# A change to a kernel

A Trainium2 kernel in Tile. Each change is traced through the code before it is run; then its result is given, and at the end why.

## The inputs

From the reference program:

~~~python
kernel_name = 'mk_cond_resid_d1_seqx_r2_324d77'
_drawn_inputs = setup_inputs
def setup_inputs(seed: int=0):
    np.random.seed(seed)
    _w = jnp.asarray
    def _rec_inputs():
        import jax
        import jax.numpy as jnp
        _rk = jax.random.key(seed)
        x = 7.22e-05 + 1 * jax.random.normal(jax.random.fold_in(_rk, 1), (16, 512, 1024), jnp.float32)
        _lenS = 512 - jax.random.randint(jax.random.fold_in(_rk, 7), (16,), 0, max(1, 512 // 4) + 1, jnp.int32)
        _lenS2 = 512 - jax.random.randint(jax.random.fold_in(_rk, 8), (16,), 0, max(1, 512 // 4) + 1, jnp.int32)
        cond_2048 = jax.random.bernoulli(jax.random.fold_in(_rk, 11), 0.5063, (16, 1024)).astype(jnp.float32)
        return (x, cond_2048)
    x, cond_2048 = _rec_inputs()
    def _L0_cond_setup():
        import jax, jax.numpy as jnp
        import numpy as np
        NH = 8
        NEG = -1e+30
        key = jax.random.key(seed)
        k1, k2, k3, k4 = jax.random.split(key, 4)
        B, D, T = (4, 512, 1024)
        x = jax.random.normal(k1, (B, D, T), dtype=jnp.float32)
        mask = jax.random.randint(k2, (B, T), 0, 2).astype(jnp.float32)
        lim = float(np.sqrt(6.0 / (D + D)))
        Wq = jax.random.uniform(k3, (D, D), dtype=jnp.float32, minval=-lim, maxval=lim)
        Wo = jax.random.uniform(k4, (D, D), dtype=jnp.float32, minval=-lim, maxval=lim)
        return {'x': x, 'mask': mask, 'Wq': Wq, 'Wo': Wo}
    _L0_cond_all = _L0_cond_setup()
    _L0_cond_in = {k: v for k, v in _L0_cond_all.items() if k in ('Wq', 'Wo')}
    del _L0_cond_all
    return {'x': x, 'cond_2048': cond_2048, 'L0_cond_Wq': _L0_cond_in['Wq'], 'L0_cond_Wo': _L0_cond_in['Wo']}
def setup_inputs(seed=0):
    import zlib
    import numpy as np
    out = dict(_drawn_inputs(seed))
    spreads = {}
    factors = {}
    for name, (base, spread) in spreads.items():
        noise = np.random.default_rng([zlib.crc32(name.encode()), seed]).standard_normal(out[name].shape)
        drawn = base * np.exp(spread * noise) if base else spread * noise
        out[name] = jnp.asarray(drawn.astype(out[name].dtype))
    for name, factor in factors.items():
        out[name] = (out[name] * factor).astype(out[name].dtype)
    return out
~~~

## The kernel

This version passes the check below. Parts that the changes do not touch are left out, as marked.

~~~python
from contextlib import ExitStack, contextmanager
import numpy as np
import concourse.bacc as bacc
import concourse.bass as bass
import concourse.tile as tile
from concourse import mybir
from concourse.bass_utils import run_bass_kernel_spmd
from concourse.masks import make_identity
F32 = mybir.dt.float32
F32R = mybir.dt.float32r
F16 = mybir.dt.float16
I32 = mybir.dt.int32
AF = mybir.ActivationFunctionType
ALU = mybir.AluOpType
AX = mybir.AxisListType
PS = bass.MemoryType.PSUM
P = 128
D = 512
T = 1024
H = 8
DK = 64
NP = H // 2
DC = D // P
TB = T // P
SCALE = 0.125
NEG = -1.0e30
C = 544
CT = C - 512
CH = C // 2
CQ = C + 2
CM = C
HG = H // 2
CI = T - 512 - 3 * P - CT
NB = TB + 1
NMIN = 384
MMAX = 60.0
MMIN = 2.0 ** -13
SX = 256.0
SW = 4096.0
XMAX = 32768.0
WMAX = 16384.0
HPO = 300
class Fast:
    def __init__(self, ctx, tc, x, x_nat, mask_t, wq_t, wo_t, out):
# ... lines 45 to 47 left out
        pool = lambda name, bufs, **k: ctx.enter_context(tc.tile_pool(name=name, bufs=bufs, **k))
# ... lines 49 to 54 left out
        self.st = {}
        self.scatters = []
        self.exp, self.pool = [], []
        self.paced, self.beat = False, None
        self.urgent, self.spare = [], []
        self.soon = []
# ... lines 61 to 63 left out
    def sb(self, shape, dt, tag, bufs=1):
        return self.one.tile(shape, dt, tag=tag, bufs=bufs, name=tag)
    def pm(self, shape):
        return self.ps_m.tile(shape, F32, tag="m", name="pm")
    def setup(self, mask_t):
        nc, const = self.nc, self.const
        B = self.B
        fixed = self.fixed = lambda name, shape, dt=F32: const.tile(shape, dt, name=name)
# ... lines 72 to 79 left out
        def iota(name, shape, pattern, base=0, mult=0, dt=F32):
            t = fixed(name, shape, dt)
            nc.gpsimd.iota(t, pattern=pattern, base=base, channel_multiplier=mult,
                           allow_small_or_imprecise_dtypes=True)
            return t
# ... lines 85 to 98 left out
    def setup2(self):
        nc, fixed = self.nc, self.fixed
        self.quad = fixed("quad", [P, HG])
        nc.vector.tensor_reduce(self.quad, self.ident.rearrange("p (r t) -> p r t", r=HG), AX.X, ALU.add)
        self.xh = fixed("xh", [P, DC, CQ], F16)
        self.xl = fixed("xl", [P, DC, CQ], F16)
# ... lines 105 to 111 left out
        self.par = fixed("par", [P, 2])
        nc.vector.tensor_tensor(self.par, self.quad[:, 0:2], self.quad[:, 2:4], ALU.add)
    def load(self, name, c, half=None, after=None):
        if name not in self.w:
            self.w[name] = tuple(self.fixed("w" + name + k, [P, DC, D], F16) for k in "hl")
        cols = slice(0, D) if half is None else slice(half * D // 2, (half + 1) * D // 2)
        raw = self.sb([P, D], F32, "xa", 13)[:, cols]
        self.once(self.nc.sync.dma_start(out=raw, in_=self.src[name][c * P:(c + 1) * P, cols]), after)
        self.raw[name, c, half] = raw, cols
    def split(self, name, c, half=None):
        nc = self.nc
        raw, cols = self.raw[name, c, half]
        hi, lo = (w[:, c, cols] for w in self.w[name])
        nc.scalar.activation(hi, raw, AF.Copy, scale=SW)
        nc.vector.scalar_tensor_tensor(lo, raw, SW, hi, ALU.mult, ALU.subtract)
    def slots(self, b0, b1):
        nc = self.nc
        B = b1 - b0
        NC = B * TB
# ... lines 131 to 136 left out
        pr = self.pm([P, B, TB])
        nc.tensor.matmul(pr, lhsT=self.tri, rhs=mh, start=True, stop=False)
        for s in range(1, TB):
            nc.tensor.matmul(pr[:, :, s:], lhsT=self.on16, rhs=mh[:, :, :TB - s], start=False, stop=(s == TB - 1))
        pn = self.pm([P, B])
        for j in range(TB):
# ... lines 143 to 145 left out
        nc.vector.tensor_tensor(base, self.tok.unsqueeze(1).broadcast_to([P, B, TB]), pr, ALU.subtract)
        nc.vector.tensor_tensor(base, base, n.unsqueeze(2).broadcast_to([P, B, TB]), ALU.add)
        slot = self.sb([P, NC], F32, "sc", 3)
        s3 = slot.rearrange("p (b j) -> p b j", j=TB)
        nc.vector.tensor_tensor(s3, pr, base, ALU.subtract)
        nc.vector.tensor_tensor(s3, s3, mb, ALU.mult)
        nc.vector.tensor_tensor(s3, s3, base, ALU.add)
        far = self.sb([P, NC], F32, "tmp", 2)
        nc.vector.tensor_scalar(far, slot, float(C), float(5 * P - C), ALU.is_ge, ALU.mult)
        nc.vector.tensor_tensor(slot, slot, far, ALU.add)
        ge = self.sb([P, NC, NB - 1], F16, "c", 3)
        nc.vector.tensor_tensor(ge, slot.unsqueeze(2).broadcast_to([P, NC, NB - 1]),
                                self.kk.unsqueeze(1).broadcast_to([P, NC, NB - 1]), ALU.is_ge)
        hi = self.sb([P, NC], F32, "tmp", 2)
        nc.vector.tensor_reduce(hi, ge, AX.X, ALU.add)
        nc.vector.scalar_tensor_tensor(self.lo[:, bs].rearrange("p b j -> p (b j)"), hi, -float(P), slot, ALU.mult, ALU.add)
        oh = self.sb([P, NC, NB], F16, "c", 3)
        nc.vector.tensor_tensor(oh, hi.unsqueeze(2).broadcast_to([P, NC, NB]),
# ... lines 164 to 167 left out
    def facts(self, b0, b1):
        nc = self.nc
        B = b1 - b0
        bs = slice(b0, b1)
        n, ok = self.n[:, bs], self.ok[:, bs]
        nc.vector.tensor_tensor(self.hit[:, bs], self.slot5.unsqueeze(1).broadcast_to([P, B, 5]),
                                n.unsqueeze(2).broadcast_to([P, B, 5]), ALU.is_lt)
        nc.vector.tensor_scalar(self.npad[:, bs], n, -1.0, float(C), ALU.mult, ALU.add)
        t = self.sb([P, B], F32, "sc", 3)
        nc.vector.tensor_scalar(ok, n, float(NMIN), None, ALU.is_ge)
# ... lines 178 to 182 left out
        e = self.sb([P, B], F32, "sc", 3)
        nc.vector.tensor_reduce(e, mb, AX.X, ALU.add)
        eh = self.sb([P, B], F16, "tmp", 2)
        nc.vector.tensor_copy(eh, e)
# ... lines 187 to 190 left out
    def index(self, b):
# ... lines 192 to 200 left out
        s["idx"] = self.sb([P, NB], I32, "idx", 7)
        i = s["at"] = nc.vector.tensor_scalar(s["idx"], pi, float(b * T), None, ALU.add).ins
        with self.behind(i):
            group = self.group[b]
# ... lines 205 to 213 left out
    def behind(self, *ins):
        with ExitStack() as st:
            for i in ins:
                st.enter_context(self.tc.issue_after(i))
            yield
    def once(self, dma, after):
        if after is not None:
            self.tc.add_manual_dep(dma.ins, after.name,
                                   mybir.DependencyInfo(mybir.DependencyClass.Sync, mybir.DependencyReason.DATA),
                                   reason="other transfers come first")
    def warm(self, n):
        t = self.ps_av.tile([P, P], F32, tag="av", name="warm")
        with self.behind(self.pe):
            for _ in range(n):
                self.nc.tensor.matmul(t, lhsT=self.on16, rhs=self.on16, start=True, stop=True)
    def post(self, transfer, before=None, urgent=True):
        if self.paced:
            (self.urgent if urgent else self.spare).append([before, transfer])
        else:
            if before:
                before()
            transfer()
    def later(self, f):
        if self.paced:
            self.soon.append(f)
        else:
            f()
    def issue(self):
        line = self.urgent or self.spare
        if line:
            before, transfer = line.pop(0)
            if before:
                before()
            transfer()
        if self.spare and self.spare[0][0]:
            self.spare[0][0]()
            self.spare[0][0] = None
    def rows(self, idx, tile):
        n = idx.shape[0]
        with self.behind(*self.pool):
            dma = self.nc.gpsimd.indirect_dma_start(out=tile[:n], out_offset=None, in_=self.x,
                                                    in_offset=bass.IndirectOffsetOnAxis(ap=idx, axis=0))
        self.once(dma, self.beat)
        self.pool = [dma.ins]
        return tile
    def gather(self, b, j):
        self.post(lambda: self.gather_now(b, j))
    def gather_now(self, b, j):
        s = self.st[b]
        if j < 4:
            s["xa"].append(self.rows(s["idx"][:, j:j + 1], self.sb([P, D], F32, "xa", 13)))
        else:
            s["xt"] = self.rows(s["idx"][:CT, 4:5], self.sb([P, D], F32, "xt"))
    def start(self, b):
        s = self.st[b] = {"xa": [], "xx": [], "v": [], "c": [], "nm": [], "corr": [], "xm": []}
        s["ms2"] = self.sb([P, 2 * DC], F32, "ms2", 2)
    def load_half(self, b, k, after=None):
        c, h = k // 2, k % 2
        t = self.sb([P, T // 2], F32, *((("xm", 2), ("ub", 3), ("xi", 4), ("xi", 4))[k // 2 if b < 2 else 0]))
        self.once(self.nc.sync.dma_start(out=t, in_=self.x_nat[b, c * P:(c + 1) * P, h * T // 2:(h + 1) * T // 2]), after)
        self.st[b]["xm"].append(t)
    def sum_half(self, b, k):
        s = self.st[b]
        with self.behind(*self.exp):
            self.nc.scalar.activation(s["xm"][k], s["xm"][k], AF.Copy, accum_out=s["ms2"][:, k:k + 1])
    def load_all(self, b, c):
        t = self.sb([P, T], F32, "xm", 2)
        self.nc.sync.dma_start(out=t, in_=self.x_nat[b, c * P:(c + 1) * P, :])
        self.st[b]["xm"].append(t)
    def xsplit(self, dst, src, scaled=False):
        nc = self.nc
        with self.tc.high_priority(offset=HPO):
            if scaled:
                nc.vector.tensor_copy(self.xh[dst], src)
                self.xs = nc.vector.tensor_tensor(self.xl[dst], src, self.xh[dst], ALU.subtract).ins
            else:
                nc.scalar.activation(self.xh[dst], src, AF.Copy, scale=SX)
                self.xs = nc.vector.scalar_tensor_tensor(self.xl[dst], src, SX, self.xh[dst], ALU.mult, ALU.subtract).ins
    def range_x(self, b, c):
        nc, s = self.nc, self.st[b]
        if c == 0:
            s["top4"] = self.sb([P, DC], F32, "top4", 2)
        nc.vector.tensor_reduce(s["top4"][:, c:c + 1], self.xh[:, c, :CM + 1], AX.X, ALU.max, apply_absolute_value=True)
        if c == DC - 1:
            nc.vector.tensor_reduce(self.big[:, b:b + 1], s["top4"], AX.X, ALU.max)
    def range_w(self, name):
        wh = self.w[name][0]
        k = self.B + "qo".index(name)
        self.nc.vector.tensor_reduce(self.big[:, k:k + 1], wh, AX.XY, ALU.max, apply_absolute_value=True)
    def ranges(self):
        nc, B = self.nc, self.B
        ok = self.sb([P, B + 2], F16, "okr")
        nc.vector.tensor_scalar(ok[:, :B], self.big[:, :B], XMAX, None, ALU.is_le)
        nc.vector.tensor_scalar(ok[:, B:], self.big[:, B:], WMAX, None, ALU.is_le)
        pe = self.pm([P, B + 2])
        nc.tensor.matmul(pe, lhsT=self.on16, rhs=ok, start=True, stop=True)
        least = self.sb([P, 1], F32, "okl")
        nc.vector.tensor_reduce(least, pe, AX.X, ALU.min)
        nc.vector.tensor_scalar(least, least, float(P), None, ALU.is_equal)
        nc.vector.tensor_scalar(self.ok, self.ok, least, None, ALU.mult)
    def xt(self, b, k):
        nc, s = self.nc, self.st[b]
        n = P if k < 4 else CT
        x = s["xa"][k] if k < 4 else s["xt"]
        if b == 0:
            pt = self.ps_s.tile([P, 2, D], F32, tag="s", name="pss")[:, 0, :DC * n].rearrange("p (c n) -> p c n", c=DC)
        else:
            pt = self.pm([P, DC, n])
        for c in range(DC):
            self.pe = nc.tensor.transpose(pt[:, c, :], x[:n, c * P:(c + 1) * P], self.ident[:n, :n]).ins
        self.last_xt = self.pe
        self.xsplit((slice(None), slice(None), slice(k * P, k * P + n)), pt)
        self.last_xs = self.xs
        if k == 4:
            ms = self.sb([P, DC], F32, "ms", 2)
            m = s["ms2"].rearrange("p (c h) -> p c h", h=2)
            if b < 2:
                with self.behind(s["at"]):
                    nc.vector.tensor_tensor(ms, m[:, :, 0], m[:, :, 1], ALU.add)
            nc.vector.tensor_scalar(ms, ms if b < 2 else s["ms2"][:, :DC], SX / T, None, ALU.mult)
            self.xsplit((slice(None), slice(None), CM), ms, True)
    def query(self, b, e, g):
# ... lines 336 to 342 left out
        for c in range(DC):
            for w, xx in ((wh, self.xh), (wh, self.xl), (wl, self.xh)):
                self.beat = nc.tensor.matmul(pq, lhsT=w[:, c, e * P:(e + 1) * P], rhs=xx[:, c, cols],
                                             start=(k == 0), stop=(k == 3 * DC - 1)).ins
                k += 1
# ... lines 348 to 351 left out
    def qsplit(self, b, e):
# ... lines 353 to 359 left out
        def spread():
            lo, up = slice(0, DK), slice(DK, P)
            nc.sync.dma_start(out=xx[lo, 0:2, :], in_=hl[lo, 0:2, :])
            nc.sync.dma_start(out=xx[up, 0:2, :], in_=hl[lo, 1:3, :])
            nc.sync.dma_start(out=xx[lo, 2:4, :], in_=hl[up, 0:2, :])
            nc.sync.dma_start(out=xx[up, 2:4, :], in_=hl[up, 1:3, :])
        self.later(spread)
        s["xx"].append(xx)
    def squares(self, v, dst, act=False, first=False):
        nc = self.nc
        sq = self.sb([P, H, DK], F32, "tmp", 2)[:, :v.shape[1]]
        if act:
            i = nc.scalar.activation(sq, v, AF.Square).ins
            if first:
                self.exp = [i]
        else:
            nc.vector.tensor_tensor(sq, v, v, ALU.mult)
        nc.vector.tensor_reduce(dst, sq, AX.X, ALU.add)
    def value(self, b, e):
        nc, s = self.nc, self.st[b]
        if e == 0:
            s["sd"] = self.sb([P, DC, H], F32, "sd")
        pv = self.pm([P, 4, P])
        for k in range(4):
            nc.tensor.transpose(pv[:, k, :], s["q"][:, e, k * P:(k + 1) * P], self.ident)
        v = self.sb([P, 4, P], F32, "v", 6)
        nc.scalar.copy(v, pv)
        s["v"].append(v)
        self.squares(v.rearrange("p k (h d) -> p (k h) d", h=2), s["sd"][:, e, :], e < 2 if b == 0 else e == 0, b == 0)
    def value_tail(self, b, g):
# ... lines 390 to 405 left out
        nc.vector.tensor_tensor(t[:, 1], v, t[:, 0].bitcast(F32), ALU.subtract)
        s["vt"].append(t)
    def shift(self, b, g):
        self.top(b, g)
        self.bottom(b, g)
    def top(self, b, g):
        nc, s = self.nc, self.st[b]
        hs = slice(HG * g, HG * g + HG)
        wide = self.smcol[g]
        sm = wide[:, :HG]
        nc.vector.tensor_reduce(sm.rearrange("p (e h) -> p e h", h=2),
                                s["sd"][:, 2 * g:2 * g + 2, :].rearrange("p e (k h) -> p e h k", h=2), AX.X, ALU.max)
        nc.vector.tensor_tensor(sm, sm, s["sdt"][:, hs], ALU.max)
        pt = self.pm([P, P])
        nc.tensor.transpose(pt, wide, self.ident)
        m = s["m"] = self.sb([P, 1], F32, "m", 2)
        nc.vector.tensor_reduce(m, pt, AX.X, ALU.max)
    def bottom(self, b, g):
# ... lines 424 to 430 left out
        nc.vector.tensor_tensor(t, nm[:, :HG], self.quad, ALU.mult)
        s["top"] = nc.vector.tensor_reduce(nm[:, HG:], t, AX.X, ALU.add).ins
        okm = self.sb([P, HG], F32, "okm")
        nc.vector.tensor_scalar(okm, nm[:, :HG], -MMAX, None, ALU.is_ge)
# ... lines 435 to 440 left out
        nc.vector.tensor_scalar(corr, corr, self.npad[:, b:b + 1], None, ALU.mult)
        s["nm"].append(nm)
        s["corr"].append(corr)
    def means(self, b):
        nc, s = self.nc, self.st[b]
        s["mq"] = self.sb([P, DC], F32, "mq", 3)
        nc.vector.tensor_scalar(s["mq"], s["q"][:, :, CM], SX, None, ALU.mult)
    def scores(self, b, p, i):
# ... lines 449 to 452 left out
        if i is None:
            pt = self.ps_s.tile([P, 2, 512], F32, tag="s", name="pss")
            for a in range(2):
                for g in range(2):
                    for r in range(HG):
                        xx, k = s["xx"][2 * p + r // 2], r % 2
                        self.beat = nc.tensor.matmul(pt[r * CT:(r + 1) * CT, g, :CH], lhsT=xx[:, 2 * k, 512:C],
                                                     rhs=xx[:, 2 * k + a, g * CH:(g + 1) * CH],
                                                     start=(a == 0), stop=(a == 1)).ins
# ... lines 462 to 468 left out
            def spread():
                s["pt"] = self.sb([P, 2, C], F32R, "pt")
                half = slice(0, DK), slice(DK, P)
                for k in range(2):
                    nc.sync.dma_start(out=s["pt"][half[k], k, :].bitcast(F32), in_=hi[half[k]].bitcast(F32))
                    nc.sync.dma_start(out=s["pt"][half[1 - k], k, :].bitcast(F32), in_=lo[half[k]].bitcast(F32))
# ... lines 475 to 477 left out
        pt = self.ps_s.tile([P, 2, 512], F32, tag="s", name="pss")
        for a in range(2):
            for g in range(2):
                self.beat = nc.tensor.matmul(pt[:, g, :CH], lhsT=xx[:, 2 * k, i * P:(i + 1) * P],
                                             rhs=xx[:, 2 * k + a, g * CH:(g + 1) * CH],
                                             start=(a == 0), stop=(a == 1)).ins
# ... lines 484 to 488 left out
    def attend(self, b, p, i, ps):
        nc, s = self.nc, self.st[b]
        if i == 1:
            s["pav"] = self.ps_av.tile([P, 2, 512], F32, tag="av", name="pav")
        for g in range(2):
            for k in (1, 0) if i < 4 else range(2):
                cols = slice(g * CH, (g + 1) * CH)
                if i < 4:
                    nc.tensor.matmul(s["pav"][k * DK:(k + 1) * DK, g, :CH], lhsT=s["v"][p][:, i, k * DK:(k + 1) * DK],
                                     rhs=ps[k][:, cols], start=(i == 1), stop=False)
                else:
                    nc.tensor.matmul(s["pav"][:, g, :CH], lhsT=s["vt"][p // 2][:, k, p % 2 * 2:p % 2 * 2 + 2, :],
                                     rhs=s["pt"][:, p % 2, cols], start=False, stop=(k == 1))
        if i == 4:
            c = self.sb([P, C], F32, "c", 3)
            nc.scalar.copy(c.rearrange("p (g c) -> p g c", g=2), s["pav"][:, :, :CH])
            s["c"].append(c)
    def recip(self, b, p):
        self.recip_sums(b, p)
        self.recip_rows(b, p)
    def recip_sums(self, b, p):
        nc, s = self.nc, self.st[b]
# ... lines 511 to 523 left out
    def recip_rows(self, b, p):
# ... lines 525 to 529 left out
            nc.vector.tensor_copy(rr, pt[:10])
        rd = self.dram.tile([10, P], F32, tag="rd", name="rd")
        nc.sync.dma_start(out=rd, in_=rr)
        rb = self.sb([P, C], F32, "rb", 2)
        for k in range(2):
            nc.sync.dma_start(out=rb[k * DK:(k + 1) * DK, :], in_=rd[5 * k:5 * k + 5, :].rearrange("k t -> (k t)")[:C]
                              .unsqueeze(0).broadcast_to([DK, C]))
        s.setdefault("rb", {})[p] = rb
    def norm(self, b, p):
        nc, s = self.nc, self.st[b]
        group = self.group[b]
        k = b - group[0]
        o = k * CT
        if p == 0:
            s["ch"] = self.sb([P, NP, 512], F16, "ch", 2) if b < self.B - 1 else self.xh[:, :, :512]
            s["cl"] = self.sb([P, NP, 512], F16, "cl", 2) if b < self.B - 1 else self.xl[:, :, :512]
            if k == 0:
                s["ct"] = self.sb([P, NP, P], F16, "cth"), self.sb([P, NP, P], F16, "ctl")
            else:
                s["ct"] = self.st[b - 1]["ct"]
            th, tl = s["ct"]
            k += len(group) * CT
            nc.vector.tensor_copy(th[:, :, k], s["mq"])
            nc.vector.tensor_tensor(tl[:, :, k], s["mq"], th[:, :, k], ALU.subtract)
        th, tl = (t[:, p, o:o + CT] for t in s["ct"])
        c = s["c"][p]
        nc.vector.tensor_tensor(c, c, s["rb"][p], ALU.mult)
        nc.vector.scalar_tensor_tensor(c[:, NMIN:], s["nh"], s["mq"][:, p:p + 1], c[:, NMIN:], ALU.mult, ALU.add)
        ch, cl = s["ch"][:, p, :], s["cl"][:, p, :]
        nc.vector.tensor_copy(ch, c[:, :512])
        nc.vector.tensor_tensor(cl, c[:, :512], ch, ALU.subtract)
        nc.vector.tensor_copy(th, c[:, 512:])
        nc.vector.tensor_tensor(tl, c[:, 512:], th, ALU.subtract)
    def product(self, ch, cl, cols, po=None, es=range(DC)):
        nc = self.nc
        if po is None:
            po = self.pm([P, D])
        wh, wl = self.w["o"]
        for e in es:
            for k, (a, w) in enumerate(((ch, wh), (ch, wl), (cl, wh))):
                nc.tensor.matmul(po[:cols.stop - cols.start], lhsT=a[:, e, cols], rhs=w[:, e, :],
                                 start=(e == 0 and k == 0), stop=(e == DC - 1 and k == 2))
        return po
    def plus(self, x, po):
        self.nc.vector.scalar_tensor_tensor(x, po, 1.0 / (SX * SW), x, ALU.mult, ALU.add)
    def project(self, b, i, *part):
        s = self.st[b]
        po = self.product(s["ch"], s["cl"], slice(i * P, (i + 1) * P), *part)
        x = s["xa"][i]
        with self.tc.high_priority(offset=HPO):
            self.plus(x, po)
        self.scatter(s["idx"][:, i:i + 1], x)
    def late(self, b, j, tag="xi", bufs=4):
        self.post(lambda: self.late_now(b, j, *(("xg", 1) if j == 4 else (tag, bufs))), urgent=j == 4)
    def late_now(self, b, j, tag, bufs):
        s = self.st[b]
        idx = s["tails"][:len(self.group[b]) * CT] if j == 4 else s["idx"][:P if j < 8 else CI, j:j + 1]
        s.setdefault("xi", {})[j] = self.rows(idx, self.sb([P, D], F32, tag, bufs)), idx
    def project_tail(self, b, *part):
        nc, s = self.nc, self.st[b]
        group = self.group[b]
        n = len(group) * CT
        m = n if "ub" in s else n + len(group)
        po = self.product(*s["ct"], slice(0, m), *part)
        if m > n:
            us = self.sb([P, D], F32, "tmp", 2)
            nc.scalar.activation(us[n:m], po[n:m], AF.Copy, scale=1.0 / (SX * SW))
            self.spread(group, [us[k:k + 1, :] for k in range(n, m)])
        x, idx = s["xi"][4]
        self.plus(x[:n], po[:n])
        self.scatter(idx, x[:n])
    def project_means(self, b):
        nc = self.nc
        group = self.group[b]
        n = len(group)
        m = self.sb([P, 2, NP, n], F16, "um")
        for k, o in enumerate(group):
            mq = self.st[o]["mq"]
            nc.vector.tensor_copy(m[:, 0, :, k], mq)
            nc.vector.tensor_tensor(m[:, 1, :, k], mq, m[:, 0, :, k], ALU.subtract)
        po = self.product(m[:, 0], m[:, 1], slice(0, n))
        us = self.sb([P, D], F32, "tmp", 2)
        nc.scalar.activation(us[:n], po[:n], AF.Copy, scale=1.0 / (SX * SW))
        self.spread(group, [us[k:k + 1, :] for k in range(n)])
    def spread(self, group, rows):
        nc = self.nc
        ud = self.dram.tile([len(group), D], F32, tag="ud", name="ud")
        for k, row in enumerate(rows):
            nc.sync.dma_start(out=ud[k:k + 1, :], in_=row)
        for k, o in enumerate(group):
            ub = self.st[o]["ub"] = self.sb([P, D], F32, "ub", 3)
            nc.sync.dma_start(out=ub, in_=ud[k:k + 1, :].broadcast_to([P, D]))
    def rest(self, b, j):
        s = self.st[b]
        def add():
            x, idx = s["xi"][j]
            n = idx.shape[0]
            self.nc.vector.tensor_tensor(x[:n], x[:n], s["ub"][:n], ALU.add)
        def leave():
            x, idx = s["xi"][j]
            self.scatter_now(idx, x[:idx.shape[0]])
        self.post(leave, add, False)
    def scatter(self, idx, x):
        self.post(lambda: self.scatter_now(idx, x))
    def scatter_now(self, idx, x):
        with self.behind(*(() if self.pool and self.pool[0] in self.scatters else self.pool)):
            dma = self.nc.gpsimd.indirect_dma_start(out=self.out, out_offset=bass.IndirectOffsetOnAxis(ap=idx, axis=0),
                                                    in_=x, in_offset=None)
        self.once(dma, self.beat)
        i = dma.ins
        self.tc.declare_no_dep(i, group="scatter", reason="the slots of all batches are different rows")
        self.tc.add_to_no_dep_group("scatter", i)
        self.scatters.append(i)
        self.pool = [i]
    def last(self, b, todo):
        for f in self.soon + todo:
            f()
        self.soon = []
        while self.urgent or self.spare:
            self.issue()
        self.paced = False
        s = self.st[b]
        self.recip(b, 3)
        pos = []
        for i in range(2):
            t = self.ps_s.tile([P, 2, D], F32, tag="s", name="pss")
            pos += [t[:, k, :] for k in range(2)]
        pos.append(self.pm([P, D]))
        for i in range(4):
            self.product(s["ch"], s["cl"], slice(i * P, (i + 1) * P), pos[i], range(3))
        self.norm(b, 3)
        tails = slice(0, len(self.group[b]) * CT)
        self.product(*s["ct"], tails, pos[4], range(1))
        for i in range(4):
            if i == 2:
                self.product(*s["ct"], tails, pos[4], range(1, 3))
            self.project(b, i, pos[i], range(3, DC))
        self.project_tail(b, pos[4], range(3, DC))
    def run(self, flag):
        B = self.B
        L = lambda f, *a: lambda: f(*a)
        S = [(p, i) for p in range(NP) for i in range(4)]
        S.insert(2, (0, None))
        S.insert(13, (1, None))
        N = len(S)
        def xt(n):
            return [(0.45, L(self.xt, n, c)) for c in range(4)] + [(0.25, L(self.xt, n, 4))]
        def query(n, e, g):
            u = [(1.37, L(self.query, n, e, g))]
            return u + [(0, L(self.qsplit, n, e))] if g else u
        def value(n, e):
            return [(0.45, L(self.value, n, e))]
        def project(o, *i):
            return [(2.6, L(self.project, o, k)) for k in i]
# ... lines 684 to 686 left out
        for i, e in enumerate(ends):
            g = list(range(ends[i - 1] + 1 if i else 0, e + 1))
            for k, b in enumerate(g):
                self.group[b] = g
                rests.setdefault(min(e + 1 + (k if e < B - 3 else k // 2), B - 1), []).append(b)
            tails[e + 1] = e
        for b in range(2):
# ... lines 694 to 715 left out
        def index1():
            with self.behind(self.last_xs):
                self.index(1)
        g1 = [(0, L(self.gather, 1, j)) for j in range(5)]
        def shift0():
            with self.tc.high_priority(offset=HPO):
                self.shift(0, 0)
        first = query(0, 0, 0) + xt(0)[3:] + [(0, L(self.facts, 0, 2))] + query(0, 1, 0) + query(0, 0, 1)
        first += [(0, index1)] + value(0, 0) + g1[:1] + query(0, 1, 1)[:1] + g1[1:2]
        first += [(0, L(self.split, "q", c, 1)) for c in range(DC)]
        first += [(0, lambda k=k: self.load_half(1, k, self.last_xt)) for k in range(2 * DC)]
        first += value(0, 1) + [(0, L(self.value_tail, 0, 0))] + query(0, 2, 0) + g1[2:3] + query(0, 2, 1)[:1] + g1[3:4]
        first += [(0, L(self.sum_half, 1, k)) for k in range(3)] + [(0, shift0)]
        for _, f in first:
            f()
        with self.behind(self.st[0]["top"]):
            for _, f in query(0, 1, 1)[1:] + query(0, 2, 1)[1:]:
                f()
        self.paced = True
        begin = g1[4:] + [(1.5, lambda: None)] + query(0, 3, 0) + value(0, 2) + query(0, 3, 1) + value(0, 3)
        begin += [(0.3, L(self.value_tail, 0, 1)), (0, L(self.means, 0))]
        begin += [(0, L(self.load, "o", c)) for c in range(DC)]
        begin += [(0, L(self.range_x, 0, c)) for c in range(DC)] + [(0, L(self.range_w, "q"))]
        groups = [(g, min(h, B)) for g, h in ((2, 4), (4, 8), (8, 12), (12, 16)) if g < B]
        todo, ready, whole = [], [], []
        for b in range(B + 1):
            o, n = b - 1, b + 1
            if b == B:
                self.last(o, todo)
                break
            free, early, late = {}, ([], []), []
            if b >= 1:
                early = [(0, L(self.recip_sums, o, 3))], [(0.1, L(self.recip_rows, o, 3))]
                late = [(0, L(self.norm, o, 3))]
            if n < B:
                if b in tails:
                    free[0] = [L(self.late, o, 4)]
                    late += [(2.6, L(self.project_tail, o))]
                for x in rests.get(b, []):
                    free.setdefault(0, []).extend(L(self.late, x, j) for j in range(5, 9))
                    late += [(0, L(self.rest, x, j)) for j in range(5, 9)]
            chunk2 = [(0, L(self.norm, o, 2))] if b else []
            P_ = (lambda *i: project(o, *i)) if b else (lambda *i: [])
            tp, bt = [(0.1, L(self.top, b, 1))], [(0.1, L(self.bottom, b, 1))]
            if n < B:
                m = xt(n)[:1] + early[0] + xt(n)[1:2] + chunk2 + xt(n)[2:3] + early[1] + xt(n)[3:] + tp + query(n, 0, 0) + query(n, 0, 1) + bt + value(n, 0)
                m += query(n, 1, 0) + late + P_(0) + query(n, 1, 1) + P_(1)
                m += [(0, L(self.range_x, n, c)) for c in range(DC)]
                r = P_(2) + value(n, 1) + [(0.25, L(self.value_tail, n, 0))] + query(n, 2, 0) + query(n, 2, 1)
                r += query(n, 3, 0) + [(0.1, L(self.top, n, 0))] + value(n, 2) + query(n, 3, 1)
                r += [(0.1, L(self.bottom, n, 0))] + P_(3) + value(n, 3)
                r += [(0.25, L(self.value_tail, n, 1)), (0, L(self.means, n))]
                if b + 2 < B:
                    m += [(0.5, L(self.index, b + 2))]
                    r[1:1] = [(0, L(self.gather, b + 2, j)) for j in range(5)]
                if b == 0:
                    for c in range(DC):
                        r.insert(1 + 3 * c, (0, L(self.split, "o", c)))
                m += r
            else:
                places = [("xi", 4), ("xa", 13)]
                come = [[L(self.late, x, j, *places[k % 2]) for j in range(5, 9)] for k, x in enumerate(rests[b])]
                leave = [[L(self.rest, x, j) for j in range(5, 9)] for x in rests[b]]
                free[0] = [L(self.late, b, 4)] + come[0]
                for c, l in zip(come[1:] + [[]], leave):
                    free[0] += c + l
                m = chunk2 + early[0] + early[1] + tp + bt + [(2.6, L(self.project_means, b))] + late + P_(0, 1, 2, 3)
            for g in groups:
                if b == g[0] - 1:
                    m.insert(7, (0.1, L(self.facts, *g)))
                if b == g[0] - 2:
                    m.insert(7 if b == 0 else 0, (0.1, L(self.slots, *g)))
            if b == 1:
                m.append((0, L(self.range_w, "o")))
            if b == B - 1:
                m.append((0.1, self.ranges))
            if b == 0:
                m = begin + m
            if b + 2 < B:
                self.start(b + 2)
                for c in range(DC):
                    at = 3 * c + (0 if b else 4)
                    free.setdefault(at, []).append(L(self.load_all, b + 2, c))
                    free.setdefault(at + 4, []).append(L(self.sum_half, b + 2, c))
            if b == 0:
                for k in range(3, 2 * DC):
                    free.setdefault(k // 2, []).append(L(self.sum_half, 1, k))
            total = sum(c for c, _ in m)
            done, pos = 0.0, 0
            for st, (p, i) in enumerate(S):
                soon, self.soon = self.soon, []
                for f in soon + free.get(st, []):
                    f()
                if i is None:
                    self.scores(b, p, None)
                else:
                    ps = [self.scores(b, 2 * p, i)]
                    if i == 2 and whole:
                        whole.pop()()
                    ps.append(self.scores(b, 2 * p + 1, i))
                for _ in range(1 if b < B - 2 else -(-len(self.urgent + self.spare) // (N - st))):
                    self.issue()
                goal = total * (st + 1) / N
                fill = []
                while pos < len(m) and (done + m[pos][0] / 2 <= goal or st == N - 1):
                    fill.append(m[pos])
                    done += m[pos][0]
                    pos += 1
                big = st >= 4 and [c >= 1 for c, _ in fill if c > 0.1][:1] == [True]
                fill = [f for _, f in fill]
                now = []
                if i in (0, 2):
                    ready, todo = todo, []
                elif i in (1, 3):
                    now, ready = ready[1::-1] + ready[2:], []
                for f in fill + now if big else now + fill:
                    f()
                if i is not None:
                    todo.append(L(self.attend, b, p, i, ps))
                if i == 3:
                    (whole if p < 3 else todo).append(L(self.attend, b, p, 4, None))
                    if p < 3:
                        free.setdefault(st + 2, []).append(L(self.recip_sums, b, p))
                        free.setdefault(st + 3, []).append(L(self.recip_rows, b, p))
                        if p < 2 or b == B - 1:
                            free.setdefault(st + 5, []).append(L(self.norm, b, p))
            self.st.pop(b - 4, None)
        bad = self.const.tile([1, 1], F32, name="bad")
        self.nc.vector.tensor_reduce(bad, self.ok[0:1, :], AX.X, ALU.add)
        self.nc.vector.tensor_scalar(flag, bad, -1.0, float(B), ALU.mult, ALU.add)
def general_batch(tc, pools, consts, b, x, mask, out):
    nc = tc.nc
    big, wrk, small, ps_s, ps_t, ps_o = pools
    ident, wq, wo = consts
    bs = bass.ds(b, 1)
    xt = big.tile([P, TB, D], F32, name="g_xt")
    nc.sync.dma_start(out=xt, in_=x[bs].rearrange("o (j p) d -> p (o j) d", p=P))
    cm = big.tile([P, T], F32, name="g_cm")
    nc.scalar.dma_start(out=cm, in_=mask[bs].broadcast_to([P, T]))
    rm = small.tile([P, TB], F32, name="g_rm")
    with nc.allow_non_contiguous_dma(reason="mask by token"):
        nc.scalar.dma_start(out=rm, in_=mask[bs].rearrange("o (j p) -> p (o j)", p=P))
    neg = big.tile([P, T], F32, name="g_neg")
    nc.vector.tensor_scalar(neg, cm, -1.0, -NEG, ALU.add, ALU.mult)
    xT = big.tile([P, DC, T], F32, name="g_xT")
    for c in range(DC):
        for g in range(2):
            pt = ps_t.tile([P, 4, P], F32, name="g_pt")
            for k in range(4):
                nc.tensor.transpose(pt[:, k, :], xt[:, 4 * g + k, c * P:(c + 1) * P], ident)
            nc.vector.tensor_copy(xT[:, c, g * 512:(g + 1) * 512], pt.rearrange("p k t -> p (k t)"))
    qT = big.tile([P, DC, T], F32, name="g_qT")
    for e in range(DC):
        for g in range(2):
            pq = ps_o.tile([P, 512], F32, name="g_po")
            for c in range(DC):
                nc.tensor.matmul(pq, lhsT=wq[:, c, e * P:(e + 1) * P], rhs=xT[:, c, g * 512:(g + 1) * 512],
                                 start=(c == 0), stop=(c == DC - 1))
            nc.scalar.copy(qT[:, e, g * 512:(g + 1) * 512], pq)
    v = big.tile([P, TB, D], F32, name="g_v")
    for j in range(TB):
        pt = ps_t.tile([P, 4, P], F32, name="g_pt")
        for e in range(DC):
            nc.tensor.transpose(pt[:, e, :], qT[:, e, j * P:(j + 1) * P], ident)
        nc.vector.tensor_copy(v[:, j, :], pt.rearrange("p k t -> p (k t)"))
    for i in range(TB):
        ctx = wrk.tile([P, D], F32, name="g_ctx")
        for h in range(H):
            r0, e = (h % 2) * DK, h // 2
            ps = ps_s.tile([P, T], F32, name="g_ps")
            for g in range(2):
                nc.tensor.matmul(ps[:, g * 512:(g + 1) * 512], lhsT=qT[r0:r0 + DK, e, i * P:(i + 1) * P],
                                 rhs=qT[r0:r0 + DK, e, g * 512:(g + 1) * 512], start=True, stop=True)
            lg = wrk.tile([P, T], F32, name="g_lg")
            nc.vector.scalar_tensor_tensor(lg, ps, SCALE, cm, ALU.mult, ALU.mult)
            nc.vector.tensor_tensor(lg, lg, neg, ALU.add)
            nc.vector.tensor_scalar(lg, lg, rm[:, i:i + 1], None, ALU.mult)
            mx = small.tile([P, 1], F32, name="g_mx")
            nc.vector.tensor_reduce(mx, lg, AX.X, ALU.max)
            nmx = small.tile([P, 1], F32, name="g_nmx")
            nc.vector.tensor_scalar(nmx, mx, -1.0, None, ALU.mult)
            z = small.tile([P, 1], F32, name="g_z")
            p = wrk.tile([P, T], F32, name="g_p")
            nc.scalar.activation(p, lg, AF.Exp, bias=nmx, scale=1.0, accum_out=z)
            rz = small.tile([P, 1], F32, name="g_rz")
            nc.vector.reciprocal(rz, z)
            pT = wrk.tile([P, TB, P], F32, name="g_pT")
            for g in range(2):
                pt = ps_t.tile([P, 4, P], F32, name="g_pt")
# ... lines 905 to 907 left out
            pc = ps_o.tile([P, DK], F32, name="g_pc")
# ... lines 909 to 912 left out
        cT = wrk.tile([P, 4, P], F32, name="g_cT")
        pt = ps_t.tile([P, 4, P], F32, name="g_pt")
        for e in range(DC):
            nc.tensor.transpose(pt[:, e, :], ctx[:, e * P:(e + 1) * P], ident)
        nc.scalar.copy(cT, pt)
        po = ps_o.tile([P, 512], F32, name="g_po")
        for e in range(DC):
            nc.tensor.matmul(po, lhsT=cT[:, e, :], rhs=wo[:, e, :], start=(e == 0), stop=(e == DC - 1))
        ot = wrk.tile([P, D], F32, name="g_ot")
        nc.vector.tensor_tensor(ot, po, xt[:, i, :], ALU.add)
        nc.sync.dma_start(out=out[bs, i * P:(i + 1) * P, :].rearrange("o p d -> (o p) d"), in_=ot)
def general(tc, x, mask, wq_t, wo_t, out, B):
    nc = tc.nc
    xb = x.rearrange("(b t) d -> b t d", t=T)
    ob = out.rearrange("(b t) d -> b t d", t=T)
    with ExitStack() as c:
        pool = lambda name, bufs, **k: c.enter_context(tc.tile_pool(name=name, bufs=bufs, **k))
        k = pool("g_k", 1)
        pools = (pool("g_big", 1), pool("g_wrk", 2), pool("g_small", 4),
                 pool("g_pss", 1, space=PS), pool("g_pst", 2, space=PS), pool("g_pso", 2, space=PS))
        ident = k.tile([P, P], F32, name="g_ident")
        make_identity(nc, ident)
        wq = k.tile([P, DC, D], F32, name="g_wq")
        nc.sync.dma_start(out=wq, in_=wq_t.rearrange("(c p) e -> p c e", p=P))
        wo = k.tile([P, DC, D], F32, name="g_wo")
        nc.scalar.dma_start(out=wo, in_=wo_t.rearrange("(c p) e -> p c e", p=P))
        with tc.For_i(0, B, 1) as b:
            general_batch(tc, pools, (ident, wq, wo), b, xb, mask, ob)
def attention_kernel(tc, x, x_nat, mask_t, mask, wq_t, wo_t, out):
    nc = tc.nc
    B = x.shape[0] // T
    with tc.tile_pool(name="flag", bufs=1) as fp:
        flag = fp.tile([1, 1], I32, name="flag")
        with ExitStack() as ctx:
            fast = Fast(ctx, tc, x, x_nat, mask_t, wq_t, wo_t, out)
            fast.run(flag)
        bad = nc.values_load(flag, min_val=0, max_val=B)
        with tc.If(bad > 0):
            first = nc.vector.memset(flag, 0)
            for i in fast.scatters:
                tc.add_manual_dep(first.ins, i.name, mybir.DependencyInfo(mybir.DependencyClass.Sync, mybir.DependencyReason.DATA),
                                  reason="the rows are written again")
            general(tc, x, mask, wq_t, wo_t, out, B)
def arrays_of(x, cond_2048, L0_cond_Wq, L0_cond_Wo):
    B = x.shape[0]
    return {
        "x_in": np.ascontiguousarray(np.transpose(x, (0, 2, 1))).reshape(B * T, D),
        "x_nat_in": np.ascontiguousarray(x),
        "mask_t_in": np.ascontiguousarray(np.transpose(cond_2048.reshape(B, TB, P), (2, 0, 1))),
        "mask_in": np.ascontiguousarray(cond_2048),
        "wq_in": np.ascontiguousarray(np.transpose(L0_cond_Wq)),
        "wo_in": np.ascontiguousarray(np.transpose(L0_cond_Wo)),
    }
def kernel(x, cond_2048, L0_cond_Wq, L0_cond_Wo):
    nc = bacc.Bacc("TRN2", target_bir_lowering=False, num_devices=1)
    arrays = arrays_of(x, cond_2048, L0_cond_Wq, L0_cond_Wo)
    aps = [nc.dram_tensor(n, a.shape, mybir.dt.from_np(a.dtype), kind="ExternalInput").ap() for n, a in arrays.items()]
    out = nc.dram_tensor("y_out", arrays["x_in"].shape, F32, kind="ExternalOutput").ap()
    with tile.TileContext(nc) as tc:
        attention_kernel(tc, *aps, out)
    r = run_bass_kernel_spmd(nc, [arrays], core_ids=[0])
    B, d, t = x.shape
    return np.ascontiguousarray(np.transpose(r.results[0]["y_out"].reshape(B, t, d), (0, 2, 1)))
~~~

## The check

Each version is built for the chip and then run in the instruction-level simulator with its race detector on. The run must end, and the outputs must be finite and agree with the reference within bounds. A version can fail by a data race, a semaphore race, a deadlock, NaN or inf, wrong values, a read of memory that it has not written, or a refusal by the build. The simulator fills memory that was never written with NaN and refuses most reads of bytes that still belong to an earlier tile. Tile gives a tile its slot at its first write; tiles of one tag take their slots in the order in which the code first writes them, while other ready work may be reordered; a deadlock over slots is found when the kernel is built.

## Change 1, to the kernel above

~~~diff
--- before.py
+++ after.py
@@ -836,9 +836,9 @@
                     (whole if p < 3 else todo).append(L(self.attend, b, p, 4, None))
                     if p < 3:
                         free.setdefault(st + 2, []).append(L(self.recip_sums, b, p))
-                        free.setdefault(st + 3, []).append(L(self.recip_rows, b, p))
+                        free.setdefault(st + 4, []).append(L(self.recip_rows, b, p))
                         if p < 2 or b == B - 1:
-                            free.setdefault(st + 5, []).append(L(self.norm, b, p))
+                            free.setdefault(st + 6, []).append(L(self.norm, b, p))
             self.st.pop(b - 4, None)
         bad = self.const.tile([1, 1], F32, name="bad")
         self.nc.vector.tensor_reduce(bad, self.ok[0:1, :], AX.X, ALU.add)
~~~

### Trace

1. The diff has one hunk with two lines, inside `if p < 3:` at the end of a stage.
   - `recip_rows(b, p)` moves from key `st + 3` to `st + 4` of `free`. It touches tags "rb" (2 buffers) and "rd" in DRAM.
   - `norm(b, p)` moves from `st + 5` to `st + 6`. It touches `s["c"][p]`, `s["rb"][p]`, `s["ch"]`, `s["cl"]` and `s["ct"]`.
   - No shape, engine or semaphore is written differently.

2. The stage numbers come first. `S` has 16 pairs, then `S.insert(2, (0, None))` and `S.insert(13, (1, None))`, so N = 18 and st runs 0 to 17. p=0 takes stages 0, 1, 3, 4; p=1 takes 5 to 8; p=2 takes 9 to 12; (1, None) is 13; p=3 takes 14 to 17. Hence `i == 3` falls at st 4, 8, 12 and 17.

3. Where does `recip_rows` now land? For p=0, 1, 2 the keys are 8, 12 and 16 (formerly 7, 11, 15). All are at most 17 and all follow `recip_sums` at 6, 10 and 14. Each runs through `for f in soon + free.get(st, [])`. The calls survive. The body is partly left out, but its printed end writes `s.setdefault("rb", {})[p] = rb`.

4. Does each `norm` still find its `rb` and `c`? `norm` for p=0 is at 10, after rows at 8; for p=1 at 14, after rows at 12. `s["c"]` for p=0 is appended by `attend(b, 0, 4, None)`, popped from `whole` at (1,2), st 7; for p=1 at (2,2), st 11; for p=2 at (3,2), st 16. All precede their uses, which closes this.

5. Can the two "rb" slots or the three "c" slots lock? `rb` of p=2 is written at st 16 and needs p=0's slot, whose last reader is `norm` at st 10. p=3's needs p=1's, read at 14. The fourth "c" comes in the next batch, after c0 was read at st 10. Every needed reader is coded before the later first write, so no cycle appears from the shift.

6. Where does `norm` for p=2 land? It is posted only under `if p < 2 or b == B - 1`. For b below 15 the work is done by `chunk2 = [(0, L(self.norm, o, 2))]` in the next trip, untouched. For b = 15 the key was 12 + 5 = 17, the last stage; it is now 12 + 6 = 18.

7. Does anything consume key 18? `free` is rebuilt each trip by `free, early, late = {}, ([], []), []`, and is read only as `free.get(st, [])` with st up to 17. The next trip, b = 16, meets `if b == B: self.last(o, todo); break` before `chunk2` is formed. `last` runs `self.soon + todo`, then `recip(b, 3)` and only `self.norm(b, 3)`. So `norm(15, 2)` is never emitted, on every schedule.

8. What does `norm(15, 2)` alone write? For p=2 it writes `ch[:, 2, :]`, `cl[:, 2, :]`, and `th, tl = (t[:, p, o:o + CT] for t in s["ct"])`, the 32 columns of batch 15's tail. For b = B − 1, `s["ch"]` is `self.xh[:, :, :512]`, a fixed tile: chunk 2 keeps the split input x of batch 15. `self.product(s["ch"], ..., range(3))` therefore reads finite but wrong data at e=2; this spoils the four full blocks of batch 15, visible only at the final comparison.

9. What of `ct`? It is `self.sb([P, NP, P], F16, "cth")` and "ctl", one buffer each, new at the group's first batch (k == 0). Inside the tile, chunk 2 columns o to o+31 of batch 15 have no other writer: the means copy `th[:, :, k]` goes to a column at or beyond `len(group) * CT`, and other members of the group write their own 32 columns. The lines that fill `ends` are left out, but whatever the group, batch 15's columns lie within `tails = slice(0, len(self.group[b]) * CT)`.

10. Who reads them? In `last`, at i == 2, `self.product(*s["ct"], tails, pos[4], range(1, 3))` takes `lhsT=a[:, e, cols]` with e=2 over all the tails. Those bytes were not written under this tile: they either still belong to the previous group's "cth" tile or were never written. The check refuses the former and holds NaN in the latter. This is met during the run, before the comparison that would show step 8's wrong rows.

11. Is the rest of batch 15 affected? Its `c[2]` and `rb[2]` tiles are simply released without the final reader, so no waiter hangs. Batches 0 to 14 keep all four `norm` calls.

12. Ranking: the dropped `norm(15, 2)` is certain. Its first visible effect should be the tail product reading unwritten or stale columns of `ct`; wrong values in the 512-slot part rank behind, since they surface only at the end. The forecast is a failure by a read of memory this tile never wrote.

Verdict before the run: it reads memory that it has not written, or goes out of bounds (chance of passing: 3 in 100).

### Result

The version read memory that it had not written, or went out of bounds.

~~~text
RuntimeError: Attempt to read data for sbuf tensor cth_14374 (id: 1855) accessed memory that's potentially conflicting with
  - cth_11576 (line 65, 
~~~

## Trying a fix

Steps 7 and 10 found this: `cth_14374` is the last group's "cth" tile, and its unwritten bytes conflict with `cth_11576`, an earlier tile of the tag made at line 65 in `sb`. The message is cut there. The repair must give `norm(15, 2)` a stage that runs.

~~~diff
--- before.py
+++ after.py
@@ -839,5 +839,5 @@
                         free.setdefault(st + 4, []).append(L(self.recip_rows, b, p))
                         if p < 2 or b == B - 1:
-                            free.setdefault(st + 6, []).append(L(self.norm, b, p))
+                            free.setdefault(min(st + 6, N - 1), []).append(L(self.norm, b, p))
             self.st.pop(b - 4, None)
         bad = self.const.tile([1, 1], F32, name="bad")
~~~

The cap leaves `norm` at stages 10 and 14 for p = 0 and 1, and puts `norm(15, 2)` at 17, after its `c` and `rb` at 16 and before `last`. Every tail column of chunk 2 is then written. The "rb" and "c" counts stay within 2 and 3. The remaining risk is a slot conflict from the later `recip_rows` in left-out lines, which seems small, since the readers still precede each reuse. Chance of passing: 92 in 100.

The patched version passed the check.

The run confirms that `min(st + 6, N - 1)` cures the fault, though the patched version was not run on a chip. The later `recip_rows` and two later `norm` keys stay; `norm(15, 2)` gives up its delay and follows its `rb` by one stage, not two. "must give `norm(15, 2)` a stage that runs" is too strong: `last` could call it. "the last group's" and the risk named for `recip_rows` rest on left-out code.

## Why change 1 failed

The deciding rule comes from the check: it refuses most reads of bytes that still belong to an earlier tile, this matmul's among them. Before the change, key 17 was the last stage, so the call ran with no stage to spare, ahead of the products in `last`.

The code shows a chip would be harmed too (not run): stale "cth" and "ctl" data and batch 15's leftover `xh` and `xl` chunk 2 would enter the output products.

The trace in hindsight. The forecast was right, by the real cause. Steps 6 and 7 decided it. Step 10 left two alternatives, and the message settles them: the bytes belonged to an earlier "cth" tile.

Step 7's "rebuilt each trip" does not hold for b = 16, where the `break` comes before the rebuild; its conclusion stands. Step 10's "Those bytes were not written under this tile" is too wide if the group has more than one batch; only batch 15's 32 columns in chunk 2 are certainly missing. Step 5's "Every needed reader" was not established there, since `ge` and `oh` in `slots` also take tag "c" with 3 buffers; the patched version, which keeps the shift for the other calls, built and ran without a deadlock.

The second fault, step 8's `xh` chunk that `norm` never overwrites, has the same cause and is gone in the patched version, where `norm` runs at 17.

To carry over. When a change adds to a stage key in a per-trip table such as `free`, compute the key for the last producer and compare it with the last stage consumed. Then check whether any later code picks up the entry for the final batch.
